# A change to a kernel

A Trainium2 kernel in raw Bass. Each change is traced through the code before it is run; then its result is given, and at the end why.

## The inputs

From the reference program:

~~~python
kernel_name = 'mk_xattn_ffn_d4_seqx_r4_92bfa8'
~~~

The reference program's inputs, by name, type and shape:

~~~text
x: float32 [16, 128, 256]
ctx_1024: float32 [16, 128, 256]
mask_1x1xSxS2_bk0: bool [1, 1, 128, 128]
L0_xattn_Wq: float32 [256, 256]
L0_xattn_bq: float32 [256]
L0_xattn_Wk: float32 [256, 256]
L0_xattn_bk: float32 [256]
L0_xattn_Wv: float32 [256, 256]
L0_xattn_bv: float32 [256]
L0_xattn_Wo: float32 [256, 256]
L0_xattn_bo: float32 [256]
L0_ffn_clip_x: float32 [1]
L0_ffn_clip_down: float32 [1]
L0_ffn_w_gate: float32 [704, 256]
L0_ffn_w_up: float32 [704, 256]
L0_ffn_w_down: float32 [256, 704]
L1_xattn_Wq: float32 [256, 256]
L1_xattn_bq: float32 [256]
L1_xattn_Wk: float32 [256, 256]
L1_xattn_bk: float32 [256]
L1_xattn_Wv: float32 [256, 256]
L1_xattn_bv: float32 [256]
L1_xattn_Wo: float32 [256, 256]
L1_xattn_bo: float32 [256]
L1_ffn_w1: float32 [1024, 256]
L1_ffn_b1: float32 [1024]
L1_ffn_w2: float32 [256, 1024]
L1_ffn_b2: float32 [256]
L2_xattn_Wq: float32 [256, 256]
L2_xattn_bq: float32 [256]
L2_xattn_Wk: float32 [256, 256]
L2_xattn_bk: float32 [256]
L2_xattn_Wv: float32 [256, 256]
L2_xattn_bv: float32 [256]
L2_xattn_Wo: float32 [256, 256]
L2_xattn_bo: float32 [256]
L2_ffn_wi: float32 [1024, 256]
L2_ffn_bi: float32 [1024]
L2_ffn_wo: float32 [256, 1024]
L2_ffn_bo: float32 [256]
L2_ffn_lora_A: float32 [8, 16, 256]
L2_ffn_lora_B: float32 [8, 1024, 16]
L2_ffn_gate_w: float32 [8, 256]
L2_ffn_gate_b: float32 [8]
L3_xattn_q_w: float32 [256, 256]
L3_xattn_k_w: float32 [256, 256]
L3_xattn_norm_w: float32 [256]
L3_xattn_gate_w: float32 [256, 256]
L3_xattn_gate_b: float32 [256]
L3_ffn_Wq: float32 [4, 256, 256]
L3_ffn_bq: float32 [4, 256]
L3_ffn_Wk: float32 [4, 256, 256]
L3_ffn_bk: float32 [4, 256]
L3_ffn_Wv: float32 [4, 256, 256]
L3_ffn_bv: float32 [4, 256]
L3_ffn_Wg1: float32 [256, 128]
L3_ffn_bg1: float32 [128]
L3_ffn_Wg2: float32 [128, 4]
L3_ffn_bg2: float32 [4]
L3_ffn_Wo: float32 [256, 256]
L3_ffn_bo: float32 [256]
~~~

## The kernel

This version passes the check below. Parts that the changes do not touch are left out, as marked.

~~~python
from contextlib import ExitStack
import concourse.bass as bass
from concourse import mybir
F32 = mybir.dt.float32
BF16 = mybir.dt.bfloat16
U8 = mybir.dt.uint8
I32 = mybir.dt.int32
ALU = mybir.AluOpType
ACT = mybir.ActivationFunctionType
AX = mybir.AxisListType
P = 128
NB = 16
D = 256
DC = D // P
# ... lines 15 to 19 left out
NS = 2
TURNS = NB // NS
BANK = 512
# ... lines 23 to 34 left out
    def sb(self, name, shape, dt=F32):
        return self.ctx.enter_context(self.nc.sbuf_tensor(f"{self.name}_{name}", shape, dt))
    def ps(self, name, shape, dt=F32):
        return self.ctx.enter_context(self.nc.psum_tensor(f"{self.name}_{name}", shape, dt))
    def sem(self, name):
        s = self.nc.alloc_semaphore(f"{self.name}_{name}")
        self.sems.append(s)
        return s
    def per_stream(self, name):
        return [self.sem(f"{name}{s}") for s in range(NS)]
# ... lines 45 to 55 left out
def apart(dve, g):
    g.pads += 1
    n = g.pads % PADS
    dve.memset(g.pad[0:1, n:n + 1], 0.0)
# ... lines 60 to 62 left out
        self.ps, self.sb = sec.sem("turned_ps"), sec.sem("turned_sb")
    def tensor(self, pe, ident):
        for n, (sources, _) in enumerate(self.lots):
# ... lines 66 to 85 left out
    def __init__(self, sec, g, kept=None):
        self.g = g
        self.std, self.t1, self.t2 = sec.sb("ln_std", [P, NB]), sec.sb("ln_t1", [P, NB]), sec.sb("ln_t2", [P, NB])
        self.r0, self.rstd = sec.sb("ln_r0", [P, NB]), sec.sb("ln_rstd", [P, NB, 1])
        self.mv = sec.sb("ln_mv", [P, NB, 2])
        if kept:
            self.mv, self.rstd = kept
        self.xn = [sec.sb(f"xn{s}", [P, D]) for s in range(NS)]
        self.s_aggr, self.s_std, self.s_step = sec.sem("ln_aggr"), sec.sem("ln_std"), sec.sem("ln_step")
        self.s_xn = sec.per_stream("xn")
# ... lines 96 to 120 left out
class Rsqrt:
    STEPS = 12
# ... lines 123 to 196 left out
    sec = Section(nc, "setup")
# ... lines 198 to 200 left out
        s_const, s_zero = sec.sem("const"), sec.sem("zero")
# ... lines 202 to 206 left out
            def _(sp):
                for q in range(4):
                    sp.dma_start(ctx_nat[:, 4 * q:4 * q + 4, :],
                                 a["ctx_1024"][4 * q:4 * q + 4].rearrange("b p d -> p b d")).then_inc(s_ctx, 16)
                sp.dma_start(g.x[:, :, :], a["x"].rearrange("b p d -> p b d")).then_inc(g.loaded["x"], 16)
                for dst, src, what in loads:
                    sp.dma_start(dst, src, allow_slow_non_contiguous=True).then_inc(g.loaded[what], 16)
                sp.wait_ge(g.loaded["x"], 16)
# ... lines 215 to 254 left out
            def _(act):
                for n in range(0, NB, 2):
                    act.wait_ge(s_ps, n + 1)
                    act.copy(g.ctxT[:, n, :, :], flat[n % 8][:, 0:D]
                             .rearrange("p (c t) -> p c t", c=DC)).then_inc(s_sb, 1)
                act.wait_ge(s_const, 6)
                load_table(act, g, ACT.Sqrt)
            @block.tensor
            def _(pe):
                pe.wait_ge(s_const, 6)
                for n in range(NB):
                    if n % 4 == 0:
                        pe.wait_ge(s_ctx, 16 * NB // 4)
                    if n == 8:
                        pe.wait_ge(s_sb, 8)
                    for c in range(DC):
                        mm = pe.transpose(flat[n % 8][:, c * P:c * P + P], ctx_nat[:, n, c * P:c * P + P],
                                          g.ident[:, :])
                    mm.then_inc(s_ps, 1)
class Seq:
    def __init__(self, b, s, v, nth, earlier):
        self.b, self.s, self.v, self.nth, self.earlier = b, s, v, nth, earlier
class FixedStep:
    def __init__(self, b, count):
        self.b, self.count = b, count
    def at(self, k):
        b = self.b + k
        if not 0 <= b < self.count:
            return None
        return Seq(b, b % 2, b // 2 + 1, lambda t: NQ * (b // 2) + 1 + t, lambda n: self.at(k - n))
class LoopStep:
    def __init__(self, eng, i, odd, known):
        self.eng, self.i, self.odd, self.known = eng, i, odd, known
# ... lines 288 to 293 left out
    def at(self, k):
        n = self.odd + k
        half = n // 2
        return Seq(2 * self.i + n, n % 2, self.snap(1, half + 1), lambda t: self.snap(NQ, NQ * half + 1 + t),
                   lambda m: self.at(k - m))
def sweep(eng, step, ahead=2, behind=2, count=NB):
    first = max(ahead, behind + 1)
    last = count - first
    for b in range(-ahead, first):
        step(FixedStep(b, count))
    with eng.Fori(1, (last - first) // 2 + 1) as i:
        known = {}
        for odd in range(first - 2, first):
            step(LoopStep(eng, i, odd, known))
    for b in range(last, count + behind):
        step(FixedStep(b, count))
PLAIN, PRUNED, MASKED, MIXED = range(4)
NJ = 4
COPIES = {PLAIN: "vvav", PRUNED: "aaaa", MASKED: "vvav", MIXED: "vvav"}
def attention(nc, g, name, kind, w, turned, needs, later=()):
    sec = Section(nc, name)
    pruned = kind == PRUNED
    first_step = 2 if kind == MIXED else 0
    LAG = 2 if pruned else 1
    with sec:
        ln = LayerNorm(sec, g, (g.kept_mv, g.kept_rstd) if kind == MIXED else None)
        S = [sec.ps(f"scores{j}", [P, BANK]) for j in range(NJ)]
        T = [sec.ps(f"probsT{n}", [P, BANK]) for n in range(2)]
        F, G = sec.ps("projected", [P, BANK]), sec.ps("values", [P, BANK])
        two = lambda ap: ap.rearrange("p (c t) -> p c t", c=DC)
        OT, RT, Y = two(G[:, 0:D]), two(G[:, D:2 * D]), G[:, 0:D]
        by_two = lambda ap: ap.rearrange("p (j a e) -> p j a e", a=2, e=DH)
        sbs = lambda nm, shape, dt=F32: [sec.sb(f"{nm}{s}", shape, dt) for s in range(2)]
        xT, ctxT, qT, kT = (sbs(n, [P, DC, P]) for n in ("xT", "ctxT", "qT", "kT"))
# ... lines 328 to 331 left out
        nm, ls, rl = sbs("nm", [P, NJ, 2 * DC]), sbs("ls", [P, NJ, DC, 2]), sbs("rl", [P, DC, NJ, 2])
# ... lines 333 to 341 left out
            s_w_ps, s_w = ({k: sec.sem(f"{n}_{k}") for k in turned} for n in ("turned_ps", "turned"))
# ... lines 343 to 386 left out
            def _(sp):
                def step(st):
                    new, cur = st.at(2), st.at(0)
                    if new:
                        if cur:
                            sp.wait_ge(s_ctx[cur.s], 16 * cur.v)
                            sp.wait_ge(s_v_ps[cur.s], cur.v)
                        sp.dma_start(ctxT[new.s][:, :, :], g.ctxT[:, new.b, :, :]).then_inc(s_ctx[new.s], 16)
                if kind != MIXED and not later:
                    sweep(sp, step)
                elif later:
                    share = -(-len(later) // NB)
                    for b in range(-2, NB - 2):
                        step(FixedStep(b, NB))
                        for dst, src, what in later[(b + 2) * share:(b + 3) * share]:
                            sp.dma_start(dst, src, allow_slow_non_contiguous=True).then_inc(g.loaded[what], 16)
# ... lines 403 to 495 left out
                def turn_probs(q, j):
                    pe.wait_ge(s_ex[q.s], q.nth(j))
                    last = q if j >= 2 else q.earlier(1)
                    if last:
                        pe.wait_ge(s_pt[(j - 2) % NJ][last.s], last.v)
                    for h in range(2 * DC):
                        mm = pe.transpose(T[j % 2][:, h * P:h * P + P], pr[q.s][:, j, h, :], g.ident[:, :])
                    mm.then_inc(s_tp[q.s], 1)
# ... lines 504 to 835 left out
def rounded(eng, out, tmp, src, scalar, sem, n, clip=None):
# ... lines 837 to 845 left out
        self.ps, self.one = bank, sec.sb(f"{name}_one", [1, 1])
# ... lines 847 to 858 left out
def fake_quant_ffn(nc, g, w):
    sec = Section(nc, "L0f")
    with sec:
        ln = LayerNorm(sec, g)
# ... lines 863 to 865 left out
        iw = [sec.sb(f"inv_{n}", [P, k]) for n, k in (("gate", FC0), ("up", FC0), ("down", DC))]
        sd, sd_row = sec.sb("down_scale", [P, DC]), sec.sb("down_row", [P, D])
        xqT = sec.sb("xqT", [P, DC, NB * P], BF16)
        wT = {n: sec.sb(f"{n}T", [P, DC, FC0 * P], BF16) for n in ("gate", "up")}
# ... lines 870 to 874 left out
        s_dr, s_t_ps, s_t_sb, s_row_ps = sec.sem("x_steps"), sec.sem("turned_ps"), sec.sem("turned_sb"), sec.sem("row_ps")
        half_col = sec.sb("amax_cols", [P, 2])
        with ExitStack() as early:
            xn_all = early.enter_context(nc.sbuf_tensor("L0f_xn_all", [P, NB, D], F32))
# ... lines 879 to 980 left out
        s_gu_ps, s_silu, s_h, s_free, s_mx = (sec.sem(n) for n in ("gate_up_ps", "silu", "h", "banks_free", "h_amax"))
        with sec.block() as block:
            @block.tensor
            def _(pe):
                with pe.Fori(1, NG + 1) as i:
                    for f in range(FC0):
                        k = f % 3
                        pe.wait_ge(s_free, FC0 * i - FC0 + f + 1)
                        for m, n in enumerate(("gate", "up")):
                            for c in range(DC):
                                mm = pe.matmul(banks[2 * k + m][:, :], wT[n][:, c, f * P:f * P + P],
                                               xqT[:, c, bass.ts(i - 1, BANK)], start=(c == 0), stop=(c == DC - 1))
                        mm.then_inc(s_gu_ps, 1)
                gm2.tensor(pe, g, half_col[:, 1:2], s_col, 2)
            @block.scalar
            def _(act):
                with act.Fori(1, NG + 1) as i:
                    for f in range(FC0):
                        act.wait_ge(s_free, FC0 * i - FC0 + f + 1)
                        act.wait_ge(s_gu_ps, FC0 * i - FC0 + f + 1)
                        act.activation(ga[:, f % 3, :], banks[2 * (f % 3)][:, :], ACT.Silu,
                                       scale=sg[:, f:f + 1]).then_inc(s_silu, 1)
# ... lines 1003 to 1024 left out
        s_hr, s_hc, s_hq, s_y, s_yt, s_x = (sec.per_stream(n) for n in (
            "h_scaled", "h_clipped", "hq", "y", "y_scaled", "x_done"))
        with sec.block() as block:
            @block.scalar
            def _(act):
                def step(old, cur, nxt):
# ... lines 1031 to 1035 left out
                    for s in range(NS):
                        if cur:
# ... lines 1038 to 1040 left out
                            act.activation(hq[:, s, :, :], h[:, :, bass.ts(cur.b(s), P)], ACT.Identity,
                                           bias=g.nmagic[:, 0:1]).then_inc(s_hq[s], 1)
# ... lines 1043 to 1068 left out
            def _(pe):
                def step(old, cur, nxt):
                    if cur:
                        for s in range(NS):
                            pe.wait_ge(s_hq[s], cur.v)
                            if old:
                                pe.wait_ge(s_yt[s], old.v)
                            for f in range(FC0):
                                mm = pe.matmul(banks[s][:, 0:D], hq[:, s, f, :], wdT[:, f, :], start=(f == 0),
                                               stop=(f == FC0 - 1))
                            mm.then_inc(s_y[s], 1)
                sweep_pairs(pe, step)
def bitlinear_ffn(nc, g, w):
    sec = Section(nc, "L1f")
    F = 1024
    FC = F // P
    with sec:
        ln = LayerNorm(sec, g)
        H, T2 = ([[sec.ps(f"{n}{s}_{m}", [P, BANK]) for m in range(2)] for s in range(NS)] for n in (
            "hidden", "h_turned"))
        XT = [H[s][0][:, 0:D] for s in range(NS)]
        sbs = lambda nm, shape, dt=F32: [sec.sb(f"{nm}{s}", shape, dt) for s in range(NS)]
# ... lines 1091 to 1101 left out
        s_f2, s_fac = ([sec.sem(f"{n}{k}") for k in range(2)] for n in ("scale", "factor"))
        s_deq = sec.sem("dequant")
        s_w2, s_qT2 = sec.sem("factors_of_w2"), sec.sem("qT_by_vector")
        s_am, s_scaled, s_qT_ps, s_qT = ([sec.per_stream(f"{n}{k}_") for k in range(2)] for n in (
            "amax", "scaled", "qT_ps", "qT"))
        s_h_ps, s_h = ([[sec.sem(f"{n}{s}_{m}") for m in range(2)] for s in range(NS)] for n in ("h_ps", "h_pre"))
        s_sq, s_gelu, s_y, s_bo, s_x = (sec.per_stream(n) for n in ("squares", "gelu", "y", "b2_added", "x_done"))
        s_ms = sec.sem("mean_square")
        s_ws, s_wps, s_wst, s_wq = sec.sem("w_sums"), sec.sem("w_mean_ps"), sec.sem("w_steps"), sec.sem("w_rounded")
        with ExitStack() as early:
# ... lines 1112 to 1119 left out
            s_t_ps, s_t_sb = sec.sem("turned_ps"), sec.sem("turned_sb")
            with sec.block() as block:
                @block.tensor
                def _(pe):
                    pe.wait_ge(s_ws, 2)
                    pe.matmul(H[1][0][:, 0:2], g.onesP[:, :], wsum[:, :], start=True, stop=True).then_inc(s_wps, 1)
                    pe.wait_ge(s_wq, 2)
                    for k in range(len(lots)):
                        if k >= 6:
                            pe.wait_ge(s_t_sb, k - 5)
                        for m in range(4):
                            mm = pe.transpose(flat[k % 6][:, :].bitcast(BF16)[:, m * P:m * P + P],
                                              lots[k][0][m], g.identb[:, :])
                        mm.then_inc(s_t_ps, 1)
                @block.scalar
                def _(act):
                    for k in range(len(lots)):
                        act.wait_ge(s_t_ps, k + 1)
                        act.copy(lots[k][1], flat[k % 6][:, :].bitcast(BF16)[:, 0:4 * P]
                                 .rearrange("p (m n) -> p m n", m=4)).then_inc(s_t_sb, 1)
                @block.vector
                def _(dve):
                    arrived(dve, g, "L1_ffn")
                    for n in range(2):
                        dve.tensor_reduce(wsum[:, n:n + 1], w[f"w{n + 1}"], AX.XY, ALU.add,
                                          apply_absolute_value=True).then_inc(s_ws, 1)
                    dve.wait_ge(s_wps, 1)
                    dve.tensor_scalar(wmean[:, :], H[1][0][:, 0:2], 1.0 / (F * D), 1e-5, ALU.mult,
                                      ALU.max).then_inc(s_wst, 1)
                    dve.wait_ge(s_wst, 1)
                    dve.reciprocal(winv[:, :], wmean[:, :]).then_inc(s_wst, 1)
# ... lines 1151 to 1155 left out
        with sec.block() as block:
            @block.gpsimd
            def _(pool):
                arrived(pool, g, "L1_ffn")
                pool.wait_ge(s_w2, 1)
# ... lines 1161 to 1167 stand in the diff
                    if q.v > 1:
                        pool.wait_ge(s_dq, q.v - 1)
                    pool.tensor_tensor(am_kept[:, :], tmp[:, 1, :], dw[:, :], ALU.mult).then_inc(s_kept, 1)
# ... lines 1171 to 1173 left out
                    for s in range(NS):
                        pool.wait_ge(s_x[s], q.v)
                    pool.tensor_tensor(deq[:, 1, :], am_kept[:, :], r, ALU.mult).then_inc(s_dq, 1)
                for n in range(TURNS + 1):
                    if n < TURNS:
# ... lines 1179 to 1182 left out
            def _(act):
                ln.scalar_start(act)
                act.activation(warm[:, :], g.eps[:, :], ACT.Gelu)
                def turn_back(q, s, m):
                    act.wait_ge(s_qT_ps[1][s], q.v)
                    return act.activation(hqT[s][:, 4 * m:4 * m + 4, :],
                                          T2[s][m][:, :].rearrange("p (c t) -> p c t", c=4),
                                          ACT.Identity, bias=g.nmagic[:, 0:1])
                def step(old, cur, nxt):
                    if old:
                        for s in range(NS):
                            act.wait_ge(s_fac[1], old.v)
                            act.activation(hs[s][:, :], hh[s][:, :], ACT.Identity, bias=g.magic[:, 0:1],
                                           scale=fac[:, 1, s:s + 1]).then_inc(s_scaled[1][s], 1)
                    if cur:
                        for s in range(NS):
                            act.wait_ge(s_h[s][1], cur.v)
# ... lines 1200 to 1203 left out
                    if nxt:
                        for s in range(NS):
                            act.wait_ge(s_fac[0], nxt.v)
                            act.activation(xs[s][:, :], ln.xn[s][:, :], ACT.Identity, bias=g.magic[:, 0:1],
                                           scale=fac[:, 0, s:s + 1]).then_inc(s_scaled[0][s], 1)
# ... lines 1209 to 1350 left out
class TopTwo:
    STEPS = 11
    def __init__(self, sec, name, rows, groups, n):
        self.shape = [rows, groups, n]
# ... lines 1355 to 1359 left out
        n, shape = TopTwo.STEPS * (v - 1), self.shape
# ... lines 1361 to 1364 left out
        src = lg
# ... lines 1366 to 1376 left out
def lora_ffn(nc, g, w):
    sec = Section(nc, "L2f")
    E, R, F = 8, 16, 1024
    FC = F // P
    with sec:
        ln = LayerNorm(sec, g)
        U = [[sec.ps(f"inner{s}_{t}", [P, BANK]) for t in range(2)] for s in range(NS)]
        X, Y = ([sec.ps(f"{n}{s}", [P, BANK]) for s in range(NS)] for n in ("x_turned", "y_ps"))
        sbs = lambda nm, shape, dt=F32: [sec.sb(f"{nm}{s}", shape, dt) for s in range(NS)]
# ... lines 1386 to 1389 left out
        lg, dl, diff = sec.sb("logits", [P, NS, E]), sec.sb("dl", [P, NS, E + 1]), sec.sb("diff", [P, NS, E])
        den, rden, vs, warm = (sec.sb(n, [P, k]) for n, k in (("den", NS), ("rden", NS), ("vs", NS), ("warm", 1)))
# ... lines 1392 to 1406 left out
        s_w_ps, s_w_act, s_w_dve = sec.sem("turned_ps"), sec.sem("turned_by_scalar"), sec.sem("turned_by_vector")
# ... lines 1408 to 1418 left out
        (s_xT_ps, s_xT, s_xTb, s_t_ps, s_lg, s_ta, s_taT_ps, s_taT, s_first, s_y_ps, s_y, s_x) = (
            sec.per_stream(n) for n in ("xT_ps", "xT", "xTb", "lora_ps", "logits", "masked", "maskedT_ps",
                                        "maskedT", "first_made", "y_ps", "y", "x_done"))
# ... lines 1422 to 1427 left out
        with sec.block() as block:
# ... lines 1429 to 1551 left out
            def _(pool):
                arrived(pool, g, "L2_ffn")
                pool.tensor_tensor(bo2[:, :], w["bo"], w["bo"], ALU.add).then_inc(s_bo2, 1)
            @block.vector
            def _(dve):
# ... lines 1557 to 1561 left out
                ps = lambda s, t: U[s][t][:, :].rearrange("p (m t) -> p m t", m=4)
                er = lambda ap: ap.rearrange("p (e r) -> p e r", e=E)
                def gate(q):
                    for s in range(NS):
                        dve.wait_ge(s_t_ps[s], q.v)
                        dve.tensor_tensor(lg[:, s, :], X[s][:, D + P:D + P + E], w["gate_b"], ALU.add
                                          ).then_inc(s_lg[s], 1)
# ... lines 1569 to 1584 left out
                def step(old, cur, nxt):
# ... lines 1586 to 1593 left out
                    if old:
# ... lines 1595 to 1599 left out
                        for s in range(NS):
                            for t in range(2):
                                dve.wait_ge(s_u_ps[1][s][t], old.v)
                                dve.tensor_tensor(u[s][t][:, :, :], ps(s, t), bi(t), ALU.add).then_inc(s_u2[s][t], 1)
# ... lines 1604 to 1609 left out
                        for s in range(NS):
# ... lines 1611 to 1614 left out
                            dve.scalar_tensor_tensor(out=g.x[:, b, :], in0=y[s][:, :], scalar=vs[:, s:s + 1],
                                                     in1=g.x[:, b, :], op0=ALU.mult, op1=ALU.add).then_inc(s_x[s], 1)
                        for s in range(NS):
                            dve.wait_ge(s_x[s], old.v)
                            apart(dve, g)
                            dve.bn_stats(g.stats[:, old.b(s), :], g.x[:, old.b(s), :])
                    if cur:
                        dve.wait_ge(s_e, cur.v)
                        dve.tensor_reduce(den[:, :], dl[:, :, 0:E], AX.X, ALU.add).then_inc(s_den, 1)
                        dve.wait_ge(s_den, cur.v)
                        dve.reciprocal(rden[:, :], den[:, :]).then_inc(s_rden, 1)
# ... lines 1626 to 1629 left out
                sweep_pairs(dve, step)
def gated_attention(nc, g, w, ctx_dram):
    sec = Section(nc, "L3a")
# ... lines 1633 to 1772 stand in the diff
                ln.vector_start(dve)
                dve.tensor_tensor(ms[:, :], ln.mv[:, :, 1], ln.rstd[:, :, 0], ALU.mult).then_inc(s_ms, 1)
                dve.wait_ge(s_ms, 1)
# ... lines 1776 to 1833 stand in the diff
    with sec:
        ln = LayerNorm(sec, g, (g.kept_mv, g.kept_rstd))
        bank = banks_of(sec)
        r, mr = sec.sb("r", [P, NB, 1]), sec.sb("mr", [P, NB])
        pooled, hid = sec.sb("pooled", [P, DC, NB]), sec.sb("hid", [HID, NB])
        lg, dg = sec.sb("logits", [NB, E]), sec.sb("spread", [NB, NB, E])
        sw = sec.sb("shares", [NB, 4])
        wt = sec.sb("shares_and_places", [NB, E])
        tk = TopTwo(sec, "top", NB, 1, E)
        s_mr, s_ps, s_pool, s_hid_ps, s_hid, s_lg_ps, s_lg, s_e, s_st, s_g_ps = (sec.sem(n) for n in (
            "mean_factors", "pooled_ps", "pooled", "hidden_ps", "hidden", "logits_ps", "logits", "exp", "steps",
# ... lines 1845 to 1861 stand in the diff
                    mm = pe.matmul(bank[0][1][0:HID, 0:NB], w["Wg1"][:, c, :], pooled[:, c, :], start=(c == 0),
                                   stop=(c == DC - 1))
                mm.then_inc(s_hid_ps, 1)
                pe.wait_ge(s_hid, 1)
# ... lines 1866 to 1871 stand in the diff
                ln.scalar_start(act)
                act.wait_ge(s_hid_ps, 1)
                act.activation(hid[:, :], bank[0][1][0:HID, 0:NB], ACT.Relu, bias=w["bg1"][:, 0:1]).then_inc(s_hid, 1)
                act.wait_ge(s_st, 1)
                act.activation(sw[:, 1:2], sw[:, 0:1], ACT.Exp).then_inc(s_e, 1)
            @block.vector
            def _(dve):
                arrived(dve, g, "L3_ffn")
# ... lines 1880 to 1892 stand in the diff
                tk.vector(dve, g, lg[:, :].unsqueeze(1), 1)
                dve.tensor_scalar(sw[:, 0:1], tk.m[:, 1:2], tk.m[:, 0:1], None, ALU.subtract).then_inc(s_st, 1)
                dve.wait_ge(s_e, 1)
                dve.tensor_scalar(sw[:, 2:3], sw[:, 1:2], 1.0, None, ALU.add).then_inc(s_st, 1)
                dve.wait_ge(s_st, 2)
                dve.reciprocal(sw[:, 2:3], sw[:, 2:3]).then_inc(s_st, 1)
# ... lines 1899 to 1903 left out
                dve.tensor_tensor(dg[:, :, :], g.ident[0:NB, 0:NB].unsqueeze(2).to_broadcast([NB, NB, E]),
                                  wt[:, :].unsqueeze(1).to_broadcast([NB, NB, E]), ALU.mult).then_inc(s_st, 1)
                dve.wait_ge(s_g_ps, 1)
                spread = bank[0][3][:, 0:NB * E].rearrange("p (b e) -> p b e", e=E)
                dve.tensor_copy(g.gates[:, :, :, 0], spread[:, :, 0:2])
                dve.tensor_scalar(g.chosen[:, :, :], spread[0:1, :, 2:4], float(E - 1), 0.0, ALU.min, ALU.max)
def finish(nc, g, out):
    sec = Section(nc, "finish")
    with sec:
        s_out = sec.sem("out")
        with sec.block() as block:
            @block.sync
            def _(sp):
                sp.dma_start(out.rearrange("b p d -> p b d"), g.x[:, :, :]).then_inc(s_out, 16)
                sp.wait_ge(s_out, 16)
def program(nc, a, out):
    g = Globals()
    with ExitStack() as whole:
        scope = [whole]
        def sb(name, shape, dt=F32):
            return scope[-1].enter_context(nc.sbuf_tensor(name, shape, dt))
# ... lines 1925 to 1932 left out
        def load(what, name, shape, src, dt=F32):
# ... lines 1934 to 1945 left out
        g.stats = sb("stats", [P, NB, 6])
        g.ctxT = sb("ctxT_all", [P, NB, DC, P])
        g.ident, g.hmask, g.causal = sb("ident", [P, P]), sb("hmask", [P, HC]), sb("causal", [P, 2, P])
# ... lines 1949 to 2050 left out
~~~

## The check

Each version is built for the chip and then run in the instruction-level simulator with its race detector on. The run must end, and the outputs must be finite and agree with the reference within bounds. A version can fail by a data race, a semaphore race, a deadlock, NaN or inf, wrong values, a read of memory that it has not written, or a refusal by the build. The simulator fills memory that was never written with NaN and refuses most reads of bytes that still belong to an earlier tile.

## Change 1, to the kernel above

~~~diff
--- before.py
+++ after.py
@@ -1161,7 +1161,7 @@
                 def add_b2(q):
                     for s in range(NS):
                         b = q.b(s)
-                        pool.wait_ge(ln.s_xn[s], q.v)
+                        pool.wait_ge(s_am[0][1], q.v)
                         pool.tensor_tensor(g.x[:, b, :], g.x[:, b, :], w["b2"], ALU.add).then_inc(s_bo[s], 1)
                 def dequant(q):
                     pool.wait_ge(s_fac[1], q.v)
@@ -1633,140 +1633,148 @@
     SCALE = D ** -0.5
     with sec:
         ln = LayerNorm(sec, g)
-        X, Z, L, H = ([sec.ps(f"{n}{s}", [P, BANK]) for s in range(NS)] for n in (
-            "turned", "gate_query", "logits_ps", "h_tilde"))
-        sbs = lambda nm, shape, dt=F32: [sec.sb(f"{nm}{s}", shape, dt) for s in range(NS)]
-        sided = lambda nm, shape: [sbs(f"{nm}{side}_", shape) for side in range(2)]
+        X, L, H = ([sec.ps(f"{n}{s}", [P, BANK]) for s in range(NS)] for n in ("turned", "logits_ps", "h_tilde"))
+        ZG, ZQ = sec.ps("gate_ps", [P, BANK]), sec.ps("query_ps", [P, BANK])
+        many = lambda k, nm, shape: [sec.sb(f"{nm}{s}", shape) for s in range(k)]
+        two = lambda ap: ap.rearrange("p (c t) -> p c t", c=DC)
         qk, gwT = sec.sb("qk", [P, DC, D]), sec.sb("gate_wT", [P, DC, D])
         ms, rs = sec.sb("ms", [P, NB]), Rsqrt(sec, "rs", NB)
-        xn, nm, xnT, qT, z, mem = (sided(n, shape) for n, shape in (
-            ("xn", [P, D]), ("nm", [P, D]), ("xnT", [P, 2, DC, P]), ("qT", [P, DC, P]), ("z", [P, D]), ("mem", [P, D])))
-        lgt, pT, d = sbs("logits", [P, 2, P]), sbs("probsT", [P, 2, P]), sbs("d", [P, D])
-        mx, den = sbs("mx", [P, 2]), sbs("den", [P, 2])
+        xn, nm, mem = (many(4, n, [P, D]) for n in ("xnorm", "nm", "mem"))
+        xnT, qT = many(2, "xnT", [P, 2, DC, P]), many(2, "qT", [P, DC, P])
+        lgt, pT, d = many(2, "logits", [P, 2, P]), many(2, "probsT", [P, 2, P]), many(2, "d", [P, D])
+        z = many(2, "z", [P, D])
+        mx, den = many(2, "mx", [P, 2]), many(2, "den", [P, 2])
         turn_w = Turned(sec, [X[0], X[1]], [square_lot(w["gate_w"], gwT)])
         s_qk_ps, s_qk, s_ms = sec.sem("qk_ps"), sec.sem("qk"), sec.sem("mean_square")
-        (s_mem, s_xn, s_nm, s_t_ps, s_t, s_q_ps, s_q, s_z, s_ez, s_base, s_l_ps, s_lg, s_mx, s_nb, s_p,
-         s_pT_ps, s_pT, s_h, s_rd, s_d1, s_d2, s_x) = (
-            [sec.per_stream(f"{n}{side}_") for side in range(2)] for n in (
-                "mem", "xn", "nm", "turned_ps", "turned", "query_ps", "query", "z", "tanh_z",
-                "xn_added", "logits_ps", "logits", "max", "neg_max", "probs", "probsT_ps", "probsT", "h_tilde",
-                "recip", "d1", "d2", "x_done"))
-        def run(eng, step):
-            sweep(eng, lambda st: step(st.at(0), st.at(1)), ahead=1, behind=0, count=TURNS)
+        s_mem = [sec.sem(f"mem{k}") for k in range(4)]
+        (s_xn, s_nm, s_t_ps, s_t, s_q_ps, s_g_ps, s_q, s_z, s_tz, s_base, s_l_ps, s_lg, s_mx, s_nb, s_p,
+         s_pT_ps, s_pT, s_h, s_rd, s_d1, s_d2, s_x) = (sec.sem(n) for n in (
+             "xn", "nm", "inputT_ps", "inputT", "query_ps", "gate_ps", "query", "z", "tanh_z", "xn_added",
+             "logits_ps", "logits", "max", "neg_max", "probs", "probsT_ps", "probsT", "h_tilde",
+             "recip", "d1", "d2", "x_done"))
+        def each_step(ahead, step):
+            for n in range(-ahead, NB + 1):
+                step(n, lambda k: 0 <= n + k < NB)
         with sec.block() as block:
             @block.sync
             def _(sp):
-                def step(st):
-                    prev, nxt = st.at(-1), st.at(1)
-                    if nxt:
-                        for s in range(NS):
-                            if prev:
-                                sp.wait_ge(s_h[prev.s][s], prev.v)
-                            sp.dma_start(mem[nxt.s][s][:, :], ctx_dram[NS * nxt.b + s, :, :]
-                                         ).then_inc(s_mem[nxt.s][s], 16)
-                sweep(sp, step, ahead=1, behind=0, count=TURNS)
+                for n in range(NB):
+                    if n >= 4:
+                        sp.wait_ge(s_h, n - 3)
+                    sp.dma_start(mem[n % 4][:, :], ctx_dram[n, :, :]).then_inc(s_mem[n % 4], 16)
             @block.tensor
             def _(pe):
                 arrived(pe, g, "L3_xattn")
                 turn_w.tensor(pe, g.ident)
                 for m in range(DC):
                     for c in range(DC):
-                        mm = pe.matmul(Z[0][:, m * D:m * D + D], w["q_w"][:, c, m * P:m * P + P], w["k_w"][:, c, :],
+                        mm = pe.matmul(ZG[:, m * D:m * D + D], w["q_w"][:, c, m * P:m * P + P], w["k_w"][:, c, :],
                                        start=(c == 0), stop=(c == DC - 1))
                 mm.then_inc(s_qk_ps, 1)
                 turn_w.wait(pe)
-                pe.wait_ge(s_qk, 1)
-                def step(cur, nxt):
-                    if cur:
-                        k = cur.s
-                        for s in range(NS):
-                            pe.wait_ge(s_q[k][s], cur.v)
-                            keys = [xnT[k][s][:, 1], g.ctxT[:, NS * cur.b + s]]
-                            for n in range(2):
-                                for c in range(DC):
-                                    mm = pe.matmul(L[s][:, n * P:n * P + P], qT[k][s][:, c, :], keys[n][:, c, :],
-                                                   start=(c == 0), stop=(c == DC - 1))
-                            mm.then_inc(s_l_ps[k][s], 1)
-                    if nxt:
-                        j = nxt.s
-                        for s in range(NS):
-                            pe.wait_ge(s_xn[j][s], nxt.v)
-                            pe.wait_ge(s_nm[j][s], nxt.v)
-                            for n, src in enumerate((xn, nm)):
-                                for c in range(DC):
-                                    mm = pe.transpose(X[s][:, n * D + c * P:n * D + c * P + P],
-                                                      src[j][s][:, c * P:c * P + P], g.ident[:, :])
-                            mm.then_inc(s_t_ps[j][s], 1)
-                    for s in range(NS):
-                        if nxt:
-                            pe.wait_ge(s_t[j][s], nxt.v)
-                            if cur:
-                                pe.wait_ge(s_z[k][s], cur.v)
-                            for c in range(DC):
-                                pe.matmul(Z[s][:, 0:D], xnT[j][s][:, 0, c, :], gwT[:, c, :], start=(c == 0),
-                                          stop=(c == DC - 1))
-                            for m in range(DC):
-                                for c in range(DC):
-                                    mm = pe.matmul(Z[s][:, D + m * P:D + m * P + P], qk[:, c, m * P:m * P + P],
-                                                   xnT[j][s][:, 1, c, :], start=(c == 0), stop=(c == DC - 1))
-                            mm.then_inc(s_q_ps[j][s], 1)
-                        if cur:
-                            pe.wait_ge(s_p[k][s], cur.v)
-                            for n in range(2):
-                                mm = pe.transpose(L[s][:, D + n * P:D + n * P + P], lgt[s][:, n, :], g.ident[:, :])
-                            mm.then_inc(s_pT_ps[k][s], 1)
-                    if cur:
-                        for s in range(NS):
-                            pe.wait_ge(s_pT[k][s], cur.v)
-                            pe.wait_ge(s_mem[k][s], 16 * cur.v)
-                            pe.matmul(H[s][:, 0:D], pT[s][:, 0, :], nm[k][s][:, :], start=True, stop=False)
-                            pe.matmul(H[s][:, 0:D], pT[s][:, 1, :], mem[k][s][:, :], start=False, stop=True
-                                      ).then_inc(s_h[k][s], 1)
-                run(pe, step)
+                def turn(n):
+                    pe.wait_ge(s_xn, n + 1)
+                    pe.wait_ge(s_nm, n + 1)
+                    if n >= 2:
+                        pe.wait_ge(s_t, n - 1)
+                    for k, src in enumerate((xn, nm)):
+                        for c in range(DC):
+                            mm = pe.transpose(X[n % 2][:, k * D + c * P:k * D + c * P + P],
+                                              src[n % 4][:, c * P:c * P + P], g.ident[:, :])
+                    mm.then_inc(s_t_ps, 1)
+                def query(n):
+                    pe.wait_ge(s_t, n + 1)
+                    if n == 0:
+                        pe.wait_ge(s_qk, 1)
+                    else:
+                        pe.wait_ge(s_q, n)
+                    for m in range(DC):
+                        for c in range(DC):
+                            mm = pe.matmul(ZQ[:, m * P:m * P + P], qk[:, c, m * P:m * P + P],
+                                           xnT[n % 2][:, 1, c, :], start=(c == 0), stop=(c == DC - 1))
+                    mm.then_inc(s_q_ps, 1)
+                def gate(n):
+                    if n >= 1:
+                        pe.wait_ge(s_z, n)
+                    for c in range(DC):
+                        mm = pe.matmul(ZG[:, 0:D], xnT[n % 2][:, 0, c, :], gwT[:, c, :], start=(c == 0),
+                                       stop=(c == DC - 1))
+                    mm.then_inc(s_g_ps, 1)
+                def logits(n):
+                    pe.wait_ge(s_q, n + 1)
+                    if n >= 2:
+                        pe.wait_ge(s_lg, n - 1)
+                        pe.wait_ge(s_pT, n - 1)
+                    keys = [xnT[n % 2][:, 1], g.ctxT[:, n]]
+                    for k in range(2):
+                        for c in range(DC):
+                            mm = pe.matmul(L[n % 2][:, k * P:k * P + P], qT[n % 2][:, c, :], keys[k][:, c, :],
+                                           start=(c == 0), stop=(c == DC - 1))
+                    mm.then_inc(s_l_ps, 1)
+                def turn_probs(n):
+                    pe.wait_ge(s_p, n + 1)
+                    if n >= 2:
+                        pe.wait_ge(s_pT, n - 1)
+                    for k in range(2):
+                        mm = pe.transpose(L[n % 2][:, D + k * P:D + k * P + P], lgt[n % 2][:, k, :], g.ident[:, :])
+                    mm.then_inc(s_pT_ps, 1)
+                def mix(n):
+                    pe.wait_ge(s_pT, n + 1)
+                    pe.wait_ge(s_mem[n % 4], 16 * (n // 4 + 1))
+                    if n >= 2:
+                        pe.wait_ge(s_d1, n - 1)
+                    pe.matmul(H[n % 2][:, 0:D], pT[n % 2][:, 0, :], nm[n % 4][:, :], start=True, stop=False)
+                    pe.matmul(H[n % 2][:, 0:D], pT[n % 2][:, 1, :], mem[n % 4][:, :], start=False, stop=True
+                              ).then_inc(s_h, 1)
+                def step(n, has):
+                    if has(0):
+                        logits(n)
+                    if has(-1):
+                        mix(n - 1)
+                    if has(2):
+                        turn(n + 2)
+                    if has(1):
+                        query(n + 1)
+                        gate(n + 1)
+                    if has(0):
+                        turn_probs(n)
+                each_step(2, step)
             @block.scalar
             def _(act):
                 ln.scalar_start(act)
                 turn_w.scalar(act)
                 act.wait_ge(s_qk_ps, 1)
-                act.copy(qk[:, :, :], Z[0][:, :].rearrange("p (c n) -> p c n", c=DC)).then_inc(s_qk, 1)
-                two = lambda ap: ap.rearrange("p (c t) -> p c t", c=DC)
-                def step(cur, nxt):
-                    if nxt:
-                        j = nxt.s
-                        for s in range(NS):
-                            act.wait_ge(s_t_ps[j][s], nxt.v)
-                            act.copy(xnT[j][s][:, :, :, :], X[s][:, :].rearrange("p (n c t) -> p n c t", n=2, c=DC)
-                                     ).then_inc(s_t[j][s], 1)
-                    if cur:
-                        k = cur.s
-                        for s in range(NS):
-                            act.wait_ge(s_nb[k][s], cur.v)
-                            act.activation(lgt[s][:, :, :], lgt[s][:, :, :], ACT.Exp, bias=mx[s][:, 1:2], scale=SCALE,
-                                           accum_out=den[s][:, 0:1]).then_inc(s_p[k][s], 1)
-                    for s in range(NS):
-                        if nxt:
-                            act.wait_ge(s_q_ps[j][s], nxt.v)
-                            act.copy(qT[j][s][:, :, :], two(Z[s][:, D:2 * D])).then_inc(s_q[j][s], 1)
-                        if cur:
-                            act.wait_ge(s_pT_ps[k][s], cur.v)
-                            act.copy(pT[s][:, :, :], two(L[s][:, D:2 * D])).then_inc(s_pT[k][s], 1)
-                    if nxt:
-                        for s in range(NS):
-                            act.wait_ge(s_z[j][s], nxt.v)
-                            act.activation(z[j][s][:, :], z[j][s][:, :], ACT.Tanh, scale=0.5).then_inc(s_ez[j][s], 1)
-                run(act, step)
+                act.copy(qk[:, :, :], ZG[:, :].rearrange("p (c n) -> p c n", c=DC)).then_inc(s_qk, 1)
+                def step(n, has):
+                    if has(0):
+                        act.wait_ge(s_nb, n + 1)
+                        act.activation(lgt[n % 2][:, :, :], lgt[n % 2][:, :, :], ACT.Exp, bias=mx[n % 2][:, 1:2],
+                                       scale=SCALE, accum_out=den[n % 2][:, 0:1]).then_inc(s_p, 1)
+                    if has(2):
+                        act.wait_ge(s_t_ps, n + 3)
+                        if n >= 0:
+                            act.wait_ge(s_l_ps, n + 1)
+                        act.copy(xnT[n % 2][:, :, :, :], X[n % 2][:, :].rearrange("p (n c t) -> p n c t", n=2, c=DC)
+                                 ).then_inc(s_t, 1)
+                    if has(1):
+                        act.wait_ge(s_q_ps, n + 2)
+                        if n >= 1:
+                            act.wait_ge(s_l_ps, n)
+                        act.copy(qT[(n + 1) % 2][:, :, :], two(ZQ[:, 0:D])).then_inc(s_q, 1)
+                    if has(0):
+                        act.wait_ge(s_pT_ps, n + 1)
+                        act.copy(pT[n % 2][:, :, :], two(L[n % 2][:, D:2 * D])).then_inc(s_pT, 1)
+                    if has(1):
+                        act.wait_ge(s_z, n + 2)
+                        act.activation(z[(n + 1) % 2][:, :], z[(n + 1) % 2][:, :], ACT.Tanh, scale=0.5
+                                       ).then_inc(s_tz, 1)
+                each_step(2, step)
                 load_table(act, g, ACT.Sqrt)
             @block.gpsimd
             def _(pool):
-                def step(cur, nxt):
-                    if nxt:
-                        j = nxt.s
-                        for s in range(NS):
-                            b = NS * nxt.b + s
-                            pool.wait_ge(s_xn[j][s], nxt.v)
-                            pool.tensor_tensor(g.x[:, b, :], g.x[:, b, :], xn[j][s][:, :], ALU.add
-                                               ).then_inc(s_base[j][s], 1)
-                run(pool, step)
+                for n in range(NB):
+                    pool.wait_ge(s_nm, n + 1)
+                    pool.tensor_tensor(g.x[:, n, :], g.x[:, n, :], xn[n % 4][:, :], ALU.add).then_inc(s_base, 1)
             @block.vector
             def _(dve):
                 arrived(dve, g, "L3_xattn")
@@ -1776,58 +1784,60 @@
                 dve.tensor_tensor(ms[:, :], ms[:, :], ln.rstd[:, :, 0], ALU.mult).then_inc(s_ms, 1)
                 dve.wait_ge(s_ms, 2)
                 r = rs.vector(dve, ms[:, :], 1.0, 1e-6, 1)
-                def step(cur, nxt):
-                    if nxt:
-                        j = nxt.s
-                        for s in range(NS):
-                            b = NS * nxt.b + s
-                            dve.tensor_scalar(xn[j][s][:, :], g.x[:, b, :], ln.mv[:, b, 0:1], ln.rstd[:, b, :],
-                                              ALU.subtract, ALU.mult).then_inc(s_xn[j][s], 1)
-                        for s in range(NS):
-                            b = NS * nxt.b + s
-                            dve.wait_ge(s_xn[j][s], nxt.v)
-                            dve.scalar_tensor_tensor(out=nm[j][s][:, :], in0=xn[j][s][:, :], scalar=r[:, bass.ds(b, 1)],
-                                                     in1=w["norm_w"], op0=ALU.mult, op1=ALU.mult
-                                                     ).then_inc(s_nm[j][s], 1)
-                    if cur:
-                        k = cur.s
-                        for s in range(NS):
-                            dve.wait_ge(s_l_ps[k][s], cur.v)
-                            dve.tensor_tensor(lgt[s][:, :, :], L[s][:, 0:D].rearrange("p (k t) -> p k t", k=2),
-                                              g.causal[:, :, :], ALU.add).then_inc(s_lg[k][s], 1)
-                            dve.wait_ge(s_lg[k][s], cur.v)
-                            dve.tensor_reduce(mx[s][:, 0:1], lgt[s][:, :, :], AX.XY, ALU.max).then_inc(s_mx[k][s], 1)
-                            dve.wait_ge(s_mx[k][s], cur.v)
-                            dve.tensor_scalar(mx[s][:, 1:2], mx[s][:, 0:1], -SCALE, None, ALU.mult
-                                              ).then_inc(s_nb[k][s], 1)
-                    if nxt:
-                        for s in range(NS):
-                            dve.wait_ge(s_q[j][s], nxt.v)
-                            dve.tensor_tensor(z[j][s][:, :], Z[s][:, 0:D], w["gate_b"], ALU.add).then_inc(s_z[j][s], 1)
-                    if cur:
-                        for s in range(NS):
-                            dve.wait_ge(s_p[k][s], cur.v)
-                            dve.reciprocal(den[s][:, 1:2], den[s][:, 0:1]).then_inc(s_rd[k][s], 1)
-                        for s in range(NS):
-                            b = NS * cur.b + s
-                            dve.wait_ge(s_rd[k][s], cur.v)
-                            dve.wait_ge(s_h[k][s], cur.v)
-                            dve.scalar_tensor_tensor(out=d[s][:, :], in0=H[s][:, 0:D], scalar=den[s][:, 1:2],
-                                                     in1=xn[k][s][:, :], op0=ALU.mult, op1=ALU.subtract
-                                                     ).then_inc(s_d1[k][s], 1)
-                            dve.wait_ge(s_d1[k][s], cur.v)
-                            dve.wait_ge(s_ez[k][s], cur.v)
-                            dve.scalar_tensor_tensor(out=d[s][:, :], in0=z[k][s][:, :], scalar=1.0, in1=d[s][:, :],
-                                                     op0=ALU.add, op1=ALU.mult).then_inc(s_d2[k][s], 1)
-                            dve.wait_ge(s_d2[k][s], cur.v)
-                            dve.wait_ge(s_base[k][s], cur.v)
-                            dve.scalar_tensor_tensor(out=g.x[:, b, :], in0=d[s][:, :], scalar=0.5, in1=g.x[:, b, :],
-                                                     op0=ALU.mult, op1=ALU.add).then_inc(s_x[k][s], 1)
-                        for s in range(NS):
-                            dve.wait_ge(s_x[k][s], cur.v)
-                            apart(dve, g)
-                            dve.bn_stats(g.stats[:, NS * cur.b + s, :], g.x[:, NS * cur.b + s, :])
-                run(dve, step)
+                def normalise(n):
+                    if n >= 4:
+                        dve.wait_ge(s_base, n - 3)
+                    dve.tensor_scalar(xn[n % 4][:, :], g.x[:, n, :], ln.mv[:, n, 0:1], ln.rstd[:, n, :],
+                                      ALU.subtract, ALU.mult).then_inc(s_xn, 1)
+                    dve.wait_ge(s_xn, n + 1)
+                    dve.scalar_tensor_tensor(out=nm[n % 4][:, :], in0=xn[n % 4][:, :], scalar=r[:, n:n + 1],
+                                             in1=w["norm_w"], op0=ALU.mult, op1=ALU.mult).then_inc(s_nm, 1)
+                def hide(n):
+                    k = n % 2
+                    dve.wait_ge(s_l_ps, n + 1)
+                    if n >= 2:
+                        dve.wait_ge(s_pT_ps, n - 1)
+                    dve.tensor_tensor(lgt[k][:, :, :], L[k][:, 0:D].rearrange("p (k t) -> p k t", k=2),
+                                      g.causal[:, :, :], ALU.add).then_inc(s_lg, 1)
+                    dve.wait_ge(s_lg, n + 1)
+                    dve.tensor_reduce(mx[k][:, 0:1], lgt[k][:, :, :], AX.XY, ALU.max).then_inc(s_mx, 1)
+                    dve.wait_ge(s_mx, n + 1)
+                    dve.tensor_scalar(mx[k][:, 1:2], mx[k][:, 0:1], -SCALE, None, ALU.mult).then_inc(s_nb, 1)
+                def take_gate(n):
+                    dve.wait_ge(s_g_ps, n + 1)
+                    dve.tensor_tensor(z[n % 2][:, :], ZG[:, 0:D], w["gate_b"], ALU.add).then_inc(s_z, 1)
+                def put_out(n):
+                    k = n % 2
+                    dve.reciprocal(den[k][:, 1:2], den[k][:, 0:1]).then_inc(s_rd, 1)
+                    dve.wait_ge(s_rd, n + 1)
+                    dve.wait_ge(s_h, n + 1)
+                    dve.scalar_tensor_tensor(out=d[k][:, :], in0=H[k][:, 0:D], scalar=den[k][:, 1:2],
+                                             in1=xn[n % 4][:, :], op0=ALU.mult, op1=ALU.subtract).then_inc(s_d1, 1)
+                    dve.wait_ge(s_d1, n + 1)
+                    dve.wait_ge(s_tz, n + 1)
+                    dve.scalar_tensor_tensor(out=d[k][:, :], in0=z[k][:, :], scalar=1.0, in1=d[k][:, :],
+                                             op0=ALU.add, op1=ALU.mult).then_inc(s_d2, 1)
+                    dve.wait_ge(s_d2, n + 1)
+                    dve.wait_ge(s_base, n + 1)
+                    dve.scalar_tensor_tensor(out=g.x[:, n, :], in0=d[k][:, :], scalar=0.5, in1=g.x[:, n, :],
+                                             op0=ALU.mult, op1=ALU.add).then_inc(s_x, 1)
+                def statistics(n):
+                    dve.wait_ge(s_x, n + 1)
+                    apart(dve, g)
+                    dve.bn_stats(g.stats[:, n, :], g.x[:, n, :])
+                def step(n, has):
+                    if has(0):
+                        hide(n)
+                    if has(-1):
+                        dve.wait_ge(s_p, n)
+                        put_out(n - 1)
+                    if has(3):
+                        normalise(n + 3)
+                    if has(-1):
+                        statistics(n - 1)
+                    if has(1):
+                        take_gate(n + 1)
+                each_step(3, step)
 def expert_gates(nc, g, w):
     sec = Section(nc, "L3g")
     E, HID = 4, 128
@@ -1845,17 +1855,23 @@
             "gates_ps"))
         corr = sec.sb("correction", [P, NB])
         s_corr = sec.sem("correction")
+        spread_r, nat = sec.sb("spread_r", [P, NB, 32]), sec.sb("pooled_rows", [P, D])
+        s_sum, s_nat, s_zero = sec.sem("sums"), sec.sem("sums_kept"), sec.sem("zeroed")
         with sec.block() as block:
             @block.tensor
             def _(pe):
                 arrived(pe, g, "L3_ffn")
                 pe.wait_ge(s_mr, 2)
                 pe.matmul(bank[0][0][:, 0:NB], g.onesP[:, :], mr[:, :], start=True, stop=True)
-                for b in range(NB):
-                    for c in range(DC):
-                        n = NB * (c + 1) + b
-                        mm = pe.matmul(bank[0][0][:, n:n + 1], g.x[:, b, c * P:c * P + P], r[:, b, :], start=True,
-                                       stop=True)
+                for k in range(NB // 4):
+                    for j in range(4):
+                        b = 4 * k + j
+                        mm = pe.matmul(bank[1][0][32 * j:32 * j + 32, 0:D], spread_r[:, b, :], g.x[:, b, :],
+                                       start=(k == 0), stop=(k == NB // 4 - 1))
+                mm.then_inc(s_sum, 1)
+                pe.wait_ge(s_nat, 1)
+                for c in range(DC):
+                    mm = pe.transpose(bank[1][1][:, c * P:c * P + P], nat[:, c * P:c * P + P], g.ident[:, :])
                 mm.then_inc(s_ps, 1)
                 pe.wait_ge(s_pool, 1)
                 for c in range(DC):
@@ -1866,6 +1882,9 @@
                 pe.matmul(bank[0][2][0:NB, 0:E], hid[:, :], w["Wg2"][:, 0, :], start=True, stop=True).then_inc(s_lg_ps, 1)
                 pe.wait_ge(s_st, 5)
                 pe.matmul(bank[0][3][:, 0:NB * E], g.onesP[0:NB, :], dg[:, :, :], start=True, stop=True).then_inc(s_g_ps, 1)
+            @block.gpsimd
+            def _(pool):
+                pool.memset(spread_r[:, :, :], 0.0).then_inc(s_zero, 1)
             @block.scalar
             def _(act):
                 arrived(act, g, "L3_ffn")
@@ -1880,13 +1899,21 @@
                 ln.vector_start(dve)
                 dve.tensor_scalar(r[:, :, 0], ln.rstd[:, :, 0], 1.0 / P, None, ALU.mult).then_inc(s_mr, 1)
                 dve.wait_ge(s_mr, 1)
+                flat_r = spread_r[:, :, :].rearrange("p b m -> p (b m)")
+                dve.wait_ge(s_zero, 1)
+                for j in range(4):
+                    dve.tensor_copy(flat_r[:, 32 * j:32 * j + 3 * 129 + 1:129], r[:, j:NB:4, 0])
                 dve.tensor_tensor(mr[:, :], r[:, :, 0], ln.mv[:, :, 0], ALU.mult).then_inc(s_mr, 1)
+                dve.wait_ge(s_sum, 1)
+                dve.tensor_copy(nat[:, :], bank[1][0][:, 0:D]).then_inc(s_nat, 1)
+                dve.tensor_copy(corr[:, :], bank[0][0][:, 0:NB]).then_inc(s_corr, 1)
                 dve.wait_ge(s_ps, 1)
-                dve.tensor_copy(corr[:, :], bank[0][0][:, 0:NB]).then_inc(s_corr, 1)
                 dve.wait_ge(s_corr, 1)
-                dve.tensor_tensor(pooled[:, :, :],
-                                  bank[0][0][:, NB:3 * NB].rearrange("p (c b) -> p c b", c=DC),
-                                  corr[:, :].unsqueeze(1).to_broadcast([P, DC, NB]), ALU.subtract).then_inc(s_pool, 1)
+                for c in range(DC):
+                    mm = dve.tensor_tensor(pooled[:, c, :].rearrange("p (k j) -> p j k", j=4),
+                                           bank[1][1][:, c * P:c * P + P].rearrange("p (j m) -> p j m", m=32)[:, :, 0:4],
+                                           corr[:, :].rearrange("p (k j) -> p j k", j=4), ALU.subtract)
+                mm.then_inc(s_pool, 1)
                 dve.wait_ge(s_lg_ps, 1)
                 dve.tensor_tensor(lg[:, :], bank[0][2][0:NB, 0:E], w["bg2"][0:NB, :], ALU.add).then_inc(s_lg, 1)
                 dve.wait_ge(s_lg, 1)
~~~

### Trace

1. The diff, in order.
 - `bitlinear_ffn`, pool: `add_b2` waits for `s_am[0][1]` instead of `ln.s_xn[s]` before it rewrites `g.x[:, b, :]`.
 - `gated_attention`, allocations: PSUM becomes `X`, `L`, `H` (two each) plus `ZG` and `ZQ`. `xn`, `nm`, `mem` get four slots, the other buffers two, and each semaphore counts single sequences.
 - Its sync, tensor, scalar, gpsimd and vector programs are rewritten as unrolled steps.
 - `expert_gates`: new `spread_r`, `nat`, `s_sum`, `s_nat`, `s_zero`. Pooling goes through 32-row column tiles into `bank[1][0]`, then transposes into `bank[1][1]`. A pool memset is added and the vector reads change.

2. `add_b2`. Must xn of both streams be finished before `g.x` changes? The name "amax", index 0 and stream 1 point to a vector reduction of stream 1's xn in turn v. Vector is strict FIFO by the Trainium skill's TensorE page, so that reduction would follow both xn writes whether the streams are looped together or one by one. The vector lines that raise `s_am` are left out. Nothing printed contradicts the order, but this remains a residual risk.

3. Allocation. Banks: 2+2+2+1+1 = 8, which fits. SBUF shrinks: `xnT` goes from four to two, and `qT` and `z` also go from four to two. New sbuf names ("xnorm0") avoid `LayerNorm`'s "xn0". Semaphores "inputT_ps" and "inputT" avoid "turned_ps" of `Turned`. Semaphore "gate_ps" shares its string with a PSUM tensor, as "correction" is shared by a tensor and a semaphore in the old gates code.

4. Start-up, by hand.
 - DVE step -3 gives `normalise(0)`, step -2 `normalise(1)`, step -1 `normalise(2)` then `take_gate(0)`.
 - PE step -2 runs `turn(0)`, step -1 runs `turn(1)`, `query(0)`, `gate(0)`.
 - ACT step -2 waits `s_t_ps` 1 and copies to `xnT[0]`. Step -1 waits 2 and copies to `xnT[1]`, then waits `s_q_ps` 1 and writes `qT[0]`, then waits `s_z` 1.
 - Does `gate(0)` overwrite `ZG` before the qk copy? `query(0)` sits ahead of it on PE and waits `s_qk` 1.
 - PE step 0: `logits(0)` needs `s_q` 1, met. `turn(2)` needs `s_xn` and `s_nm` 3 (DVE step -1) and `s_t` 1. `query(1)` needs `s_t` 2 and `s_q` 1. `gate(1)` needs `s_z` 1. `turn_probs(0)` needs `s_p` 1, which ACT gives first in its step 0 after `hide(0)`. All are reachable.

5. Middle trip, n = 6, for a cycle.
 - PE: `logits(6)` needs `s_q` 7 (ACT step 5), `s_lg` 5, `s_pT` 5. `mix(5)` needs `s_pT` 6 (ACT step 5) and `s_d1` 4 (DVE step 4). `turn(8)` needs `s_xn` 9 (DVE step 5) and `s_t` 7. `gate(7)` needs `s_z` 7 (DVE step 5).
 - ACT: `s_nb` 7 from `hide(6)`; `s_t_ps` 9 and `s_l_ps` 7 from PE step 6; `s_q_ps` 8; `s_pT_ps` 7; finally `s_z` 8.
 - DVE: `hide(6)`, then `s_p` 6, `s_h` 6 (`mix(5)`), `s_tz` 6 (ACT step 4), `s_base` 6, `normalise(9)` with `s_base` 6, and `take_gate(7)` with `s_g_ps` 8.
 - PE's `turn_probs(6)` needs only ACT's exp, which needs only `hide(6)`. No loop closes.
 - The tail at n = 16 runs `mix(15)` with `s_pT` 16 and `put_out(15)` with `s_p` 16. Both are reached.

6. Slot reuse with four buffers. `normalise(9)` writes `xn[1]` and `nm[1]`, last used by index 5. Is index 5 finished? The pool read is closed by `s_base` 6. `put_out(5)` comes earlier in the same DVE step and waits `s_h` 6, so `mix(5)` and the earlier `turn(5)` are done (matmuls complete in program order). Its own read of `xn[1]` is closed by `s_d1` 6. For `mem`, DMA n waits `s_h` n-3, which is `mix(n-4)`. One DMA per semaphore is in flight: n = 4 waits for `mix(0)`, itself gated by 16, and `mix(4)` then waits for 32.

7. Slot reuse with two buffers.
 - `xnT[0]` for n+2 waits `s_l_ps` n+1, behind query and gate n on PE.
 - `qT[(n+1)%2]` waits `s_l_ps` n, so `logits(n-1)` is done.
 - `lgt[k]` in `hide(n)` waits `s_pT_ps` n-1.
 - `pT` written at n follows `s_pT_ps` n+1, queued after `mix(n-1)` and hence after `mix(n-2)`.
 - `den[k]` is rewritten by exp(n) after `s_nb` n+1. `put_out(n-2)` ran a DVE step before and had waited for `s_d1`.
 - `z[(n+1)%2]` is rewritten after `put_out(n-1)` waited `s_d2`.

8. PSUM conflicts. `L[k]` holds logits and turned probabilities. `logits(n)` waits both readers of n-2. `turn_probs(n)` waits `s_p` n+1, after the DVE read in `hide(n)`. `ZG` is read only by DVE, and `gate(n)` waits `s_z` n. `ZQ`'s reader is ACT, and `query(n)` waits `s_q` n. `X` is covered by `s_t` n-1, `H` by `s_d1` n-1. Accumulation groups within a bank run one after another, so a later `start` clears only finished groups' bits.

9. `g.x` in attention. Pool's add waits `s_nm` n+1, and DVE had waited `s_xn` n+1 before nm, so the raw read is finished. The last DVE write waits `s_base` n+1, and `bn_stats` waits `s_x`. Arithmetic matches the old: 0.5*(z+1)*(h/den - xn) + x + xn.

10. `spread_r`. The slice starts at 32j with step 129 and stop 32j+388: four places, 32j+129k. For j = 3 the last is 96+387 = 483, inside 512. Place 32j+129k = 32(4k+j)+k, so `spread_r[:, 4k+j, k]` receives r of 4k+j, as `r[:, j:NB:4, 0]` supplies. The pool memset is ordered by `s_zero`. The copies precede the increment of `s_mr` to 2 on the same FIFO engine, and PE waits for 2.

11. The column-tile sums. Each j writes partitions 32j to 32j+31, so `start` at k = 0 clears only its own quadrant by the Trainium skill's PSUM page. The four open groups lie in different quadrants, so they do not disturb each other. Start partitions 0, 32, 64, 96 are legal. Row 32j+k ends with the sum for b = 4k+j, other rows with zero, so `nat` is fully defined. `s_sum` sits on the last matmul.

12. Reading back. `corr` comes from `bank[0][0]`, written before `s_sum`, while PE works in `bank[1][1]`. The transposes wait `s_nat`. The view "(j m)" with m 0:4 gives [j, k], matching `pooled` and `corr` viewed "(k j) -> j k". One PSUM input per vector instruction is legal, and `s_corr` is waited for. The body of `banks_of` is left out; four banks in `bank[0]` suggest a second such row.

13. Weighing. The attention rewrite closes everywhere. The riskiest new access is pool's write of `g.x` in `add_b2`, closed by the `s_am[0][1]` wait only through the unseen vector order. In the rewrite the closest is `normalise(n+3)` overwriting `xn`, closed by `dve.wait_ge(s_h, n + 1)` and `dve.wait_ge(s_base, n - 3)`. A pass is forecast.

Verdict before the run: it passes the check (chance of passing: 84 in 100).

### Result

The version passed the check. It also gave the right result on a Trainium2 chip.

## Why change 1 passed

A near version failed with a data race:

~~~text
PsumBankConflict: PSUM bank conflict (core 0): Activation READ(L3a_gate_query0) and the earlier PE WRITE(L3a_gate_query0) both use PSUM bank 2, partitions 0-31, and nothing orders them: the earlier instruction is PE instruction #4541 and engine Activation is only synchronized with PE instructions through #4539.
Prior Instruction I-8258 :  PE Matmult out=[dt.float32@L3a_gate_query0_set:[[512, 128], [1, 256]]] in=[dt.float32@L3a_gate_wT_set+256:[[512, 128], [1, 256]], dt.float32@L3a_xnT0_set+128:[[512, 128], [1, 128]]] start_tensor_calc=False stop_tensor_calc=True tile_size=(128, 128) tile_position=(0, 0)  update:S[L3a_gate_ps]++1
[cut]
~~~

From that version to this one (the hunks that bear on the fault; 3 others are left out):

~~~diff
--- before.py
+++ after.py
@@ -1634,6 +1634,6 @@
     with sec:
         ln = LayerNorm(sec, g)
-        X, Z, L, H = ([sec.ps(f"{n}{s}", [P, BANK]) for s in range(NS)] for n in (
-            "turned", "gate_query", "logits_ps", "h_tilde"))
+        X, L, H = ([sec.ps(f"{n}{s}", [P, BANK]) for s in range(NS)] for n in ("turned", "logits_ps", "h_tilde"))
+        ZG, ZQ = sec.ps("gate_ps", [P, BANK]), sec.ps("query_ps", [P, BANK])
         many = lambda k, nm, shape: [sec.sb(f"{nm}{s}", shape) for s in range(k)]
         two = lambda ap: ap.rearrange("p (c t) -> p c t", c=DC)
@@ -1685,17 +1685,18 @@
                 def query(n):
                     pe.wait_ge(s_t, n + 1)
-                    if n < 2:
+                    if n == 0:
                         pe.wait_ge(s_qk, 1)
                     else:
-                        pe.wait_ge(s_z, n - 1)
-                        pe.wait_ge(s_q, n - 1)
+                        pe.wait_ge(s_q, n)
                     for m in range(DC):
                         for c in range(DC):
-                            mm = pe.matmul(Z[n % 2][:, D + m * P:D + m * P + P], qk[:, c, m * P:m * P + P],
+                            mm = pe.matmul(ZQ[:, m * P:m * P + P], qk[:, c, m * P:m * P + P],
                                            xnT[n % 2][:, 1, c, :], start=(c == 0), stop=(c == DC - 1))
                     mm.then_inc(s_q_ps, 1)
                 def gate(n):
+                    if n >= 1:
+                        pe.wait_ge(s_z, n)
                     for c in range(DC):
-                        mm = pe.matmul(Z[n % 2][:, 0:D], xnT[n % 2][:, 0, c, :], gwT[:, c, :], start=(c == 0),
+                        mm = pe.matmul(ZG[:, 0:D], xnT[n % 2][:, 0, c, :], gwT[:, c, :], start=(c == 0),
                                        stop=(c == DC - 1))
                     mm.then_inc(s_g_ps, 1)
@@ -1759,5 +1761,5 @@
                         if n >= 1:
                             act.wait_ge(s_l_ps, n)
-                        act.copy(qT[(n + 1) % 2][:, :, :], two(Z[(n + 1) % 2][:, D:2 * D])).then_inc(s_q, 1)
+                        act.copy(qT[(n + 1) % 2][:, :, :], two(ZQ[:, 0:D])).then_inc(s_q, 1)
                     if has(0):
                         act.wait_ge(s_pT_ps, n + 1)
@@ -1804,5 +1806,5 @@
                 def take_gate(n):
                     dve.wait_ge(s_g_ps, n + 1)
-                    dve.tensor_tensor(z[n % 2][:, :], Z[n % 2][:, 0:D], w["gate_b"], ALU.add).then_inc(s_z, 1)
+                    dve.tensor_tensor(z[n % 2][:, :], ZG[:, 0:D], w["gate_b"], ALU.add).then_inc(s_z, 1)
                 def put_out(n):
                     k = n % 2
~~~

The near version broke on one PSUM bank shared by the gate and query products. There `query(n)` signals `s_q_ps`, then `gate(n)` follows on PE with no wait of its own.

In the near version, `act.copy` read `Z[(n + 1) % 2][:, D:2 * D]` after `s_q_ps` while `gate` wrote `Z[n % 2][:, 0:D]`. The columns differ, but the bank and partitions are the same. The message names an Activation read of `L3a_gate_query0` and PE #4541, which reads `L3a_gate_wT` and updates `L3a_gate_ps`. Activation was synchronised only through #4539, likely query's last matmul. The read is likely the `qT` copy, since the `qk` copy is fenced by `s_qk`.

Here `ZG` and `ZQ` are separate tensors of one bank each. `pe.wait_ge(s_q, n)` keeps the next query off `ZQ` until ACT has copied it. `pe.wait_ge(s_z, n)` keeps the next gate off `ZG` until vector has read it. The first `ZG` reader, the `qk` copy, is closed by `pe.wait_ge(s_qk, 1)` in `query(0)`, ahead of `gate(0)`.

The deciding rule is in the message and the Trainium skill's PSUM page: two engines' accesses to one bank and quadrant must be ordered, even at disjoint columns.

The trace in hindsight. The forecast was right. Step 8 decided it, with step 4's check of the `qk` copy.

Step 8 is false in "`ZG` is read only by DVE": ACT also reads it once, in `act.copy(qk[:, :, :], ZG[:, :]...)`; step 4 had closed that read through `s_qk`. Step 5 is false in "`turn_probs(6)` needs only ACT's exp": it also waits for `s_pT` 5, already met because `mix(5)` waited for 6.

Step 2 rested on left-out vector lines that raise `s_am`, and step 12 on the left-out `banks_of`. The pass settles both doubts for the simulator, and the right result on the chip agrees. Step 13 ranked `add_b2` as riskiest; the near run instead shows the gate and query bank as a place where a close version failed.

To carry over. When per-stream PSUM buffers are repacked so that two products share a bank, check that the reader of the first is ordered against the matmul writing the second, even at disjoint columns; a semaphore on the first product alone does not order it.
